# A change to a kernel

A Trainium2 kernel in raw Bass. Each change is traced through the code before it is run; then its result is given, and at the end why.

## The inputs

The reference program's inputs, by name, type and shape:

~~~text
x: float32 [32, 256, 128]
L0_tok_filt: float32 [8, 128]
L0_tok_W_k: float32 [1024, 64]
L0_tok_b_k: float32 [64]
L0_attn_Wq: float32 [64, 64]
L0_attn_bq: float32 [64]
L0_attn_Wk: float32 [64, 64]
L0_attn_bk: float32 [64]
L0_attn_Wv: float32 [64, 64]
L0_attn_bv: float32 [64]
L0_attn_Wo: float32 [64, 64]
L0_attn_bo: float32 [64]
L0_ffn_Wg: float32 [64, 8]
L0_ffn_bg: float32 [8]
L0_ffn_bias: float32 [8]
L0_ffn_W1: float32 [8, 64, 128]
L0_ffn_b1: float32 [8, 128]
L0_ffn_W2: float32 [8, 128, 64]
L0_ffn_b2: float32 [8, 64]
~~~

## The kernel

This version passes the check below. Parts that the changes do not touch are left out, as marked.

~~~python
from contextlib import ExitStack
import numpy as np
import concourse.bass as bass
from concourse import mybir
F32 = mybir.dt.float32
F32R = mybir.dt.float32r
U32 = mybir.dt.uint32
ALU = mybir.AluOpType
ACT = mybir.ActivationFunctionType
AX = mybir.AxisListType
SEQS, LEN, DIN = 32, 256, 128
TAPS, D = 8, 64
WIN = LEN - TAPS
HALF = WIN // 2
PAIR = 2
GROUPS = SEQS // PAIR
TOK = PAIR * WIN
EXPERTS, HID = 8, 128
EPAIRS = EXPERTS // 2
CHUNKS = 2 * PAIR
VCOLS = PAIR * D + 4
EPS = 1e-5
EXP_LN_SET = 6
KSCALE = D ** -0.5
HTAPS = TAPS // 2
SPAN = WIN + HTAPS
C_BTOK, C_BQ, C_BK, C_BO, C_B1, C_B2, C_FILT, C_BV = 0, 1, 2, 3, 4, 12, 16, 24
# ... lines 28 to 32 left out
def audio_tower(nc, xt, wtok, cols, const, wqk, wv, wot, rows, bdg, w1, w2, out, weights_dram):
    ctx = ExitStack()
    with ctx:
        def sb(name, shape, dt=F32):
            return ctx.enter_context(nc.sbuf_tensor(name, shape, dt))
        def bank(name):
            return ctx.enter_context(nc.psum_tensor(name, [128, 512], F32))
        def sem(name):
            return ctx.enter_context(nc.semaphore(name))
        wtok_sb = sb("wtok_sb", [128, TAPS, D])
        wconv = sb("wconv", [128, HTAPS, 2, D])
        wconv_hi = sb("wconv_hi", [128, HTAPS, 2 * D], F32R)
        wconv_lo = sb("wconv_lo", [128, HTAPS, 2 * D], F32R)
# ... lines 46 to 58 stand in the diff
        wval = sb("wval", [128, VCOLS])
        bval = sb("bval", [128, VCOLS])
        wg_sb = sb("wg_sb", [128, 2 * EXPERTS])
        w1_sb = sb("w1_sb", [128, EXPERTS, HID])
        w1_hi = sb("w1_hi", [128, EXPERTS, HID], F32R)
        w1_lo = sb("w1_lo", [128, EXPERTS, HID], F32R)
# ... lines 65 to 69 left out
        x_sb = [sb(f"x{i}", [128, PAIR, LEN]) for i in range(2)]
        x_hi = sb("x_hi", [128, PAIR, LEN], F32R)
        x_lo = sb("x_lo", [128, PAIR, LEN], F32R)
        late = sb("late", [D, PAIR, WIN])
        hsum = sb("hsum", [128, WIN])
        h = [sb(f"h{i}", [128, WIN]) for i in range(2)]
        h2 = [sb(f"h2_{i}", [128, WIN]) for i in range(2)]
        sq = [sb(f"sq{i}", [128, WIN]) for i in range(2)]
        lnv = [sb(f"lnv{i}", [128, WIN]) for i in range(2)]
# ... lines 79 to 88 stand in the diff
        nmax = sb("nmax", [128, PAIR, 2])
        psum_p = sb("psum_p", [128, PAIR, 2])
        rsum = sb("rsum", [128, PAIR, 2])
        rmask = sb("rmask", [128, PAIR, 2])
        p_sb = [sb(f"p{b}", [128, 2, WIN]) for b in range(PAIR)]
        pt_sb = [sb(f"pt{b}", [128, 2, WIN]) for b in range(PAIR)]
# ... lines 95 to 106 left out
        cw1 = sb("cw1", [128, CHUNKS, EXPERTS])
        cw2 = sb("cw2", [128, CHUNKS, EXPERTS])
        cw = sb("cw", [128, EXPERTS, CHUNKS])
        ct_sb = sb("ct_sb", [CHUNKS * EXPERTS, HALF])
        cb = sb("cb", [128, EPAIRS, TOK])
# ... lines 112 to 118 stand in the diff
        bank_b = bank("bank_b")
        par_conv = sem("par_conv")
        par_const = sem("par_const")
        par_attn = sem("par_attn")
        par_moe = sem("par_moe")
# ... lines 124 to 126 left out
        set_dve = sem("set_dve")
# ... lines 128 to 143 left out
        xn2_ready = sem("xn2_ready")
        thi = sem("thi")
        tlo = sem("tlo")
        xhi = sem("xhi")
        xlo = sem("xlo")
# ... lines 149 to 155 stand in the diff
        mask_ready = sem("mask_ready")
        sc_done = sem("sc_done")
        nmax_ready = sem("nmax_ready")
        ex_ready = sem("ex_ready")
        rs_ready = sem("rs_ready")
# ... lines 161 to 167 left out
        topk = sem("topk")
# ... lines 169 to 174 left out
        l1_done = sem("l1_done")
        hid_ready = [sem("hid_even"), sem("hid_odd")]
        y_done = sem("y_done")
# ... lines 178 to 183 left out
        TOPK = 10
        def after(eng, s, value):
            if not isinstance(value, int) or value > 0:
                eng.wait_ge(s, value)
        def hold(eng, s, value):
            eng.wait_ge(s, value)
            eng.sem_inc(passed, 1)
        def after_hold(eng, s, value):
            if not isinstance(value, int) or value > 0:
                hold(eng, s, value)
        def run(iteration, eng):
# ... lines 195 to 197 left out
            iteration(1, 1, True, True, True, True, False)
            with eng.Fori(0, (GROUPS - 4) // 2) as i:
                iteration(i * 2 + 2, 0, True, True, True, True, True)
                iteration(i * 2 + 3, 1, True, True, True, True, True)
            iteration(GROUPS - 2, 0, False, True, True, True, True)
# ... lines 203 to 212 stand in the diff
                after(eng, fin_done, m)
                eng.tensor_tensor(total[:, :], acc[0][:, :], acc[1][:, :], ALU.add).then_inc(sum_ready, 1)
            else:
                eng.wait_ge(sum_ready, 3 * m + p - 1)
                eng.tensor_tensor(total[:, :], total[:, :], acc[p % 2][:, :], ALU.add).then_inc(sum_ready, 1)
        block = ctx.enter_context(nc.Block())
        @block.sync
        def _(sp):
            sp.dma_start(wtok_sb[:, :, :], wtok).then_inc(par_conv, 16)
            sp.dma_start(cst[:, :], const).then_inc(par_const, 16)
            for dst, src in ((wqk_sb[0:D, :], wqk), (wqk_sb[D:128, :], wqk), (wv_sb[:, :], wv), (wot_sb[:, :], wot),
                             (row[:, :], rows)):
                sp.dma_start(dst, src).then_inc(par_attn, 16)
            for dst, src in ((w1_sb[0:D, :, :], w1), (w1_sb[D:128, :, :], w1), (w2_sb[:, :, :], w2),
                             (wg_sb[:, :], bdg)):
                sp.dma_start(dst, src).then_inc(par_moe, 16)
            def store_weights(m):
                hold(sp, ct_ready, m + 1)
                for half in range(2):
                    after_hold(sp, cb_in[half], 32 * m)
                sp.dma_start(weights_dram.rearrange("e (j t) -> (e j) t", j=CHUNKS),
                             ct_sb[:, :]).then_inc(ct_stored, 16)
            def spread(m, half):
                if half == 0:
                    hold(sp, ct_stored, 16 * m + 16)
                    after_hold(sp, acc_ready, 4 * m)
                for s in range(2):
                    src = weights_dram.rearrange("(p s) t -> s p t", s=2)[s:s + 1, 2 * half:2 * half + 2, :]
                    sp.dma_start(cb[s * D:s * D + D, 2 * half:2 * half + 2, :],
                                 src.to_broadcast([D, 2, TOK])).then_inc(cb_in[half], 16)
            def iteration(t, odd, d_, c_, n_, m_, f_):
                d, c, m, f = t + 2, t + 1, t - 1, t - 2
                if d_:
                    after_hold(sp, xh_ready, d - 1)
                    after_hold(sp, xl_ready, d - 1)
                    if not (isinstance(t, int) and d == 0):
                        sp.dma_start(x_sb[odd][:, :, :], xt[d]).then_inc(x_in[odd], 16)
                if m_:
                    store_weights(m)
                if f_:
                    hold(sp, out_ready, f + 1)
                    sp.dma_start(out[f], h2[odd][:, :]).then_inc(o_out[odd], 16)
# ... lines 255 to 263 stand in the diff
        @block.gpsimd
        def _(pool):
            pool.memset(eps[:, :], EPS).then_inc(set_pool, 1)
            def scale(n, b):
                pool.wait_ge(rm_ready, 2 * n + b + 1)
                pool.tensor_tensor(p_sb[b][0:HALF, :, :], p_sb[b][0:HALF, :, :],
                                   rmask[0:HALF, b, :].unsqueeze(2).to_broadcast([HALF, 2, WIN]),
                                   ALU.mult).then_inc(p_ready, 1)
            def iteration(t, odd, d_, c_, n_, m_, f_):
                d, n, m, f = t + 2, t, t - 1, t - 2
                if f_:
                    add(pool, f, 2)
                if n_:
                    scale(n, 0)
                    scale(n, 1)
                if d_:
                    pool.wait_ge(xh_ready, d + 1)
                    pool.tensor_tensor(x_lo[:, :, :], x_sb[odd][:, :, :], x_hi[:, :, :].bitcast(F32),
                                       ALU.subtract).then_inc(xl_ready, 1)
                if m_:
                    add(pool, m, 1)
            run(iteration, pool)
        @block.scalar
        def _(act):
# ... lines 288 to 290 left out
            act.dma_start(col[:, :], cols).then_inc(par_conv, 16)
            act.dma_start(x_sb[0][:, :, :], xt[0]).then_inc(x_in[0], 16)
            def exps(n, b):
                act.wait_ge(nmax_ready, 2 * n + b + 1)
                after(act, pt_done, 2 * n + b - 1)
                after(act, rs_ready, 2 * n + b - 1)
                for i in range(2):
                    last = act.activation(p_sb[b][0:HALF, i, :], bank_s[b][0:HALF, i * WIN:(i + 1) * WIN], ACT.Exp,
                                          bias=nmax[0:HALF, b, i:i + 1], accum_out=psum_p[0:HALF, b, i:i + 1])
                last.then_inc(ex_ready, 1)
            def relu(m, e):
# ... lines 302 to 308 stand in the diff
                after(act, var[which], g)
                act.activation(sq[which][:, :], src[:, 0:WIN], ACT.Square).then_inc(sqr[which], 1)
            def rsqrt(g, which, src, used):
                act.wait_ge(var[which], g + 1)
                act.activation(lnv[which][:, :], src[:, WIN:2 * WIN], ACT.Ln, bias=eps[:, :]).then_inc(lnd[which], 1)
# ... lines 314 to 322 stand in the diff
                act.activation(pt_sb[b][0:HALF, :, :], bank_s[b][0:HALF, 0:TOK].rearrange("p (a b) -> p a b", a=2),
                               ACT.Copy).then_inc(pt_ready, 1)
            def later_taps(c):
                act.wait_ge(conv_done, c + 1)
                after(act, hsum_ready, c)
                act.activation(late[:, :, :],
                               bank_a[D:128, 0:PAIR * SPAN].rearrange("p (a b) -> p a b", a=PAIR)[:, :, HTAPS:SPAN],
# ... lines 330 to 339 stand in the diff
                d, c, n, m = t + 2, t + 1, t, t - 1
                if m_:
                    relu(m, 1)
                if n_:
# ... lines 344 to 387 stand in the diff
                    relu(n, 0)
                if d_:
                    square(d, 0, bank_b)
                if c_:
                    exps(c, 0)
            run(iteration, act)
        @block.vector
        def _(dve):
            dve.memset(warm[:, :], 0.0).then_inc(warm_ready, 1)
            dve.wait_ge(par_conv, 16 * N_CONV)
            dve.tensor_tensor(wconv[:, :, :, :], wtok_sb[:, :, :].rearrange("p (s f) k -> p f s k", s=2),
                              col[:, C_FILT:C_FILT + TAPS].rearrange("p (s f) -> p f s", s=2).unsqueeze(3)
                              .to_broadcast([128, HTAPS, 2, D]), ALU.mult).then_inc(set_conv, 1)
            dve.wait_ge(set_conv, 1)
            wide_w = wconv[:, :, :, :].rearrange("p f s k -> p f (s k)")
            dve.tensor_copy(wconv_hi[:, :, :], wide_w).then_inc(set_conv, 1)
            dve.wait_ge(set_conv, 2)
            dve.tensor_tensor(wconv_lo[:, :, :], wide_w, wconv_hi[:, :, :].bitcast(F32),
# ... lines 406 to 421 stand in the diff
                    dve.tensor_copy(wval[rows_j, 130 + j:131 + j], wqk_sb[rows_j, D:D + 1])
                dve.tensor_tensor(gbias[:, :], row[:, R_BG:R_BG + 32], row[:, R_BIAS:R_BIAS + 32], ALU.add)
                dve.tensor_copy(bval[:, PAIR * D:VCOLS], row[:, R_QK0:R_QK0 + 4]).then_inc(set_dve, 1)
            def value_weights():
                dve.wait_ge(set_pe, 1)
                for b in range(PAIR):
                    rows_b = slice(b * D, b * D + D)
                    dve.tensor_copy(wval[rows_b, b * D:b * D + D], bank_y[0][rows_b, 0:D])
                    last = dve.tensor_copy(bval[:, b * D:b * D + D], bank_y[0][:, D:2 * D])
                last.then_inc(set_dve, 1)
# ... lines 432 to 446 stand in the diff
                after(dve, sum_ready, 3 * m + (-1, 0, 1, 1)[p])
                dve.scalar_tensor_tensor(out=acc[p % 2][:, :], in0=bank_y[p % 2][:, 0:TOK],
# ... lines 449 to 455 stand in the diff
            def recip(n, b):
                dve.wait_ge(ex_ready, 2 * n + b + 1)
                after(dve, p_ready, 2 * n + b - 1)
                dve.reciprocal(rsum[0:HALF, b, :], psum_p[0:HALF, b, :]).then_inc(rs_ready, 1)
                dve.wait_ge(rs_ready, 2 * n + b + 1)
                dve.wait_ge(mask_ready, n + 1)
                dve.tensor_tensor(rmask[0:HALF, b, :], rsum[0:HALF, b, :], mask[0:HALF, :, b],
                                  ALU.mult).then_inc(rm_ready, 1)
            T = slice(0, HALF)
            def by_chunk(a):
                return a.rearrange("p (a b) -> p a b", a=CHUNKS)
            def wide(a):
                return a.unsqueeze(2).to_broadcast([HALF, CHUNKS, EXPERTS])
            def seen(m, k):
                dve.wait_ge(topk, TOPK * m + k)
            def logits(m):
                dve.wait_ge(gate_done, m + 1)
                dve.tensor_tensor(lg[T, :, :].rearrange("p (b i) e -> p i b e", b=PAIR),
                                  bank_s[0][T, 0:CHUNKS * EXPERTS].rearrange("p (i b e) -> p i b e", i=2, b=PAIR),
                                  gbias[T, :].rearrange("p (i b e) -> p i b e", i=2, b=PAIR), ALU.add).then_inc(topk, 1)
            def largest(m):
                hold(dve, topk, TOPK * m + 1)
                for j in range(CHUNKS):
                    last = dve.max(top[T, j, :], lg[T, j, :])
                last.then_inc(topk, 1)
            def difference(m):
                seen(m, 2)
                dve.tensor_tensor(dlt[T, :], top[T, :, 1], top[T, :, 0], ALU.subtract).then_inc(dlt_ready, 1)
            def indices(m):
                for j in range(CHUNKS):
                    last = dve.max_index(topi[T, j, :], top[T, j, :], lg[T, j, :])
                last.then_inc(topk, 1)
            def denominator(m):
                seen(m, 3)
                dve.tensor_copy(topf[T, :, :], topi[T, :, 0:2]).then_inc(topk, 1)
                dve.wait_ge(eg_ready, m + 1)
                dve.tensor_scalar(den[T, :], eg[T, :], 1.0, None, ALU.add).then_inc(topk, 1)
            def one_hot(m):
                iota = by_chunk(row[T, R_IOTA:R_IOTA + 32])
                seen(m, 5)
                dve.reciprocal(gw1[T, :], den[T, :]).then_inc(topk, 1)
                dve.tensor_tensor(oh1[T, :, :], iota, wide(topf[T, :, 0]), ALU.is_equal)
                dve.tensor_tensor(oh2[T, :, :], iota, wide(topf[T, :, 1]), ALU.is_equal).then_inc(topk, 1)
            def weights(m):
                seen(m, 6)
                dve.tensor_tensor(gw2[T, :], eg[T, :], gw1[T, :], ALU.mult).then_inc(topk, 1)
                seen(m, 7)
                dve.tensor_tensor(cw1[T, :, :], oh1[T, :, :], wide(gw1[T, :]), ALU.mult)
            def second_weight(m):
                seen(m, 8)
                dve.tensor_tensor(cw2[T, :, :], oh2[T, :, :], wide(gw2[T, :]), ALU.mult).then_inc(topk, 1)
            def both_weights(m):
                seen(m, 9)
                after(dve, ct_done, m)
                dve.tensor_tensor(cw[T, :, :].rearrange("p e j -> p j e"), cw1[T, :, :], cw2[T, :, :],
                                  ALU.add).then_inc(topk, 1)
            def both_taps(c):
                dve.wait_ge(late_ready, c + 1)
                after(dve, h_ready, c)
                for b in range(PAIR):
                    last = dve.tensor_tensor(hsum[b * D:b * D + D, :], bank_a[0:D, b * SPAN:b * SPAN + WIN],
                                             late[:, b, :], ALU.add)
                last.then_inc(hsum_ready, 1)
            def keep_weights(m):
                dve.wait_ge(ct_done, m + 1)
                after(dve, ct_stored, 16 * m)
                dve.tensor_copy(ct_sb[:, :], bank_a[0:CHUNKS * EXPERTS, WIN:WIN + HALF]).then_inc(ct_ready, 1)
            def normalise(c):
                dve.wait_ge(rsd[0], c + 1)
                after(dve, v_done, c)
                after(dve, tlo, c)
                dve.tensor_tensor(xn[:, :], bank_b[:, 0:WIN], rstd[0][:, :], ALU.mult).then_inc(xn_ready, 1)
            def normalise_2(n):
                dve.wait_ge(rsd[1], n + 1)
                after(dve, gate_done, n)
                after(dve, xlo, n)
                dve.tensor_tensor(xn2[:, :], bank_s[0][:, 0:WIN], rstd[1][:, :], ALU.mult).then_inc(xn2_ready, 1)
            def keep_values(c):
                dve.wait_ge(v_done, c + 1)
                after(dve, pv_done, c)
                dve.tensor_tensor(v_sb[0:HALF, :, :],
                                  bank_s[1][0:HALF, 0:2 * VCOLS].rearrange("p (a b) -> p a b", a=2),
                                  bval[0:HALF, :].unsqueeze(1).to_broadcast([HALF, 2, VCOLS]),
# ... lines 539 to 551 stand in the diff
                dve.tensor_scalar(kmask[0:HALF, :, :], v_sb[0:HALF, :, 130:132], 0.0, None,
                                  ALU.not_equal).then_inc(kmask_ready, 1)
                dve.wait_ge(kmask_ready, c + 1)
                dve.scalar_tensor_tensor(out=mask[0:HALF, :, :], in0=v_sb[0:HALF, :, 128:130], scalar=0.0,
                                         in1=kmask[0:HALF, :, :], op0=ALU.not_equal,
                                         op1=ALU.mult).then_inc(mask_ready, 1)
            def iteration(t, odd, d_, c_, n_, m_, f_):
# ... lines 559 to 561 left out
                if m_:
                    keep_weights(m)
                if f_:
                    add(dve, f, 3)
                if n_:
                    recip(n, 1)
                if c_:
                    normalise(c)
                if f_:
                    dve.wait_ge(fin_done, f + 1)
# ... lines 572 to 578 stand in the diff
                    dve.wait_ge(pv_done, n + 1)
                    after(dve, o_out[odd], 8 * (n - odd))
                    dve.scalar_tensor_tensor(out=h2[odd][:, :], in0=bank_s[0][:, 0:WIN], scalar=col[:, C_BO:C_BO + 1],
                                             in1=h[odd][:, :], op0=ALU.add, op1=ALU.add).then_inc(h2_ready, 1)
                if c_:
# ... lines 584 to 587 left out
                if m_:
                    weigh(m, 0)
                    weigh(m, 1)
                if c_:
                    keep_values(c)
                if n_:
                    normalise_2(n)
                if c_:
                    masks(c)
                if d_:
                    both_taps(d)
                    if isinstance(t, int) and d == 0:
                        attention_parameters()
# ... lines 601 to 607 stand in the diff
                if c_:
                    rowmax(c, 0)
                if n_:
                    denominator(n)
                if m_:
                    weigh(m, 2)
                if n_:
                    one_hot(n)
                if c_:
                    rowmax(c, 1)
                if n_:
                    weights(n)
                    second_weight(n)
                if c_:
                    recip(c, 0)
                if n_:
# ... lines 624 to 626 left out
        def _(pe):
            def bounded(groups):
                return min(groups, GROUPS) if isinstance(groups, int) else groups
            def conv(c, steps):
                passes = [(w, x, j) for w, x in ((wconv_hi, x_hi), (wconv_lo, x_hi), (wconv_hi, x_lo))
                          for j in range(HTAPS)]
                for k in steps:
                    w, x, j = passes[k]
                    if k == 0:
                        pe.wait_ge(xh_ready, c + 1)
                        after(pe, hsum_ready, c)
                        after(pe, ct_ready, c - 2)
                        after(pe, out_ready, c - 3)
                    if isinstance(c, int) and c == 0 and k == HTAPS:
                        pe.wait_ge(set_conv, 3)
                    if k == 2 * HTAPS:
                        pe.wait_ge(xl_ready, c + 1)
                    last = pe.matmul(bank_a[:, 0:PAIR * SPAN].rearrange("p (a b) -> p a b", a=PAIR), w[:, j, :],
# ... lines 645 to 662 stand in the diff
                for j in range(2):
                    for i in range(2):
                        at = j * WIN + i * HALF
                        last = pe.transpose(bank_s[b][0:HALF, at:at + HALF],
                                            p_sb[b][0:HALF, i, j * HALF:(j + 1) * HALF], ident[0:HALF, 0:HALF])
                last.then_inc(pt_done, 1)
            def turn_weights(m):
                pe.wait_ge(topk, TOPK * m + TOPK)
                pe.wait_ge(hsum_ready, bounded(m + 3))
                if isinstance(m, int) and m + 2 >= GROUPS:
                    pe.wait_ge(ct_ready, m)
                pe.transpose(bank_a[0:CHUNKS * EXPERTS, WIN:WIN + HALF], cw[0:HALF, :, :].rearrange("p e j -> p (e j)"),
                             ident[0:HALF, 0:HALF]).then_inc(ct_done, 1)
            def hidden(m, par, e):
# ... lines 677 to 686 stand in the diff
                after(pe, acc_ready, 4 * m + p - 1)
                for s in range(2):
                    last = pe.matmul(bank_y[p % 2][s * D:s * D + D, 0:TOK], w2_sb[:, 2 * p + s, :],
                                     hid[2 * (p % 2) + s][:, :], start=True, stop=True)
                last.then_inc(y_done, 1)
            def centre(g, which, dst, src):
                pe.matmul(dst[:, 0:WIN], center, src[:, :], start=True, stop=True).then_inc(cen[which], 1)
            def variance(g, which, dst):
                pe.wait_ge(sqr[which], g + 1)
# ... lines 696 to 708 stand in the diff
                pe.wait_ge(hsum_ready, bounded(f + 4))
                pe.wait_ge(ct_ready, bounded(f + 2))
                if isinstance(f, int) and f + 3 >= GROUPS:
                    pe.wait_ge(out_ready, f)
                for b in range(PAIR):
                    last = pe.matmul(bank_a[b * D:b * D + D, 0:WIN], fold, total[:, b * WIN:(b + 1) * WIN],
                                     start=True, stop=True)
                last.then_inc(fin_done, 1)
            def first_centre(c, par):
# ... lines 718 to 720 left out
                after(pe, qkl_ready, 2 * c)
                centre(c, 0, bank_b, h[par])
            def attend(n):
                pe.wait_ge(pt_ready, 2 * n + 2)
                for j in range(2):
                    for b in range(PAIR):
                        last = pe.matmul(bank_s[0][b * D:b * D + D, 0:WIN], v_sb[0:HALF, j, b * D:b * D + D],
                                         pt_sb[b][0:HALF, j, :], start=(j == 0), stop=(j == 1))
                last.then_inc(pv_done, 1)
# ... lines 730 to 740 stand in the diff
                    last = pe.matmul(bank_s[1][0:HALF, i * VCOLS:(i + 1) * VCOLS], xn[:, i * HALF:(i + 1) * HALF],
                                     wval[:, :], start=True, stop=True)
                last.then_inc(v_done, 1)
            def iteration(t, odd, d_, c_, n_, m_, f_):
                d, c, n, m, f = t + 2, t + 1, t, t - 1, t - 2
# ... lines 746 to 753 stand in the diff
                    expert_out(f, 3)
                if c_:
# ... lines 756 to 773 stand in the diff
                if c_:
                    if isinstance(t, int) and c == 0:
                        parameter_products()
# ... lines 777 to 815 stand in the diff
def constants():
    half = np.arange(128) // D
    same = (half[:, None] == half[None, :]).astype(np.float32)
    eye = np.eye(128, dtype=np.float32)
# ... lines 820 to 824 left out
def kernel(x, L0_tok_filt, L0_tok_W_k, L0_tok_b_k, L0_attn_Wq, L0_attn_bq, L0_attn_Wk, L0_attn_bk, L0_attn_Wv,
# ... lines 826 to 846 left out
    arrays = {
        "xt": a["x"].reshape(GROUPS, PAIR, LEN, DIN).transpose(0, 3, 1, 2),
# ... lines 849 to 862 left out
    out = nc.dram_tensor("out", [GROUPS, 128, WIN], F32, kind="ExternalOutput").ap()
    weights_dram = nc.dram_tensor("weights", [EXPERTS, TOK], F32).ap()
    audio_tower(nc, *aps, out, weights_dram)
    r = run_bass_kernel_spmd(nc, [arrays], core_ids=[0])
    return r.results[0]["out"].reshape(SEQS, D, WIN).transpose(0, 2, 1)
~~~

## The check

Each version is built for the chip and then run in the instruction-level simulator with its race detector on. The run must end, and the outputs must be finite and agree with the reference within bounds. A version can fail by a data race, a semaphore race, a deadlock, NaN or inf, wrong values, a read of memory that it has not written, or a refusal by the build. The simulator fills memory that was never written with NaN and refuses most reads of bytes that still belong to an earlier tile. The race detector takes semaphore waits and drains, with what follows from them, as order. Queue order serves between TensorE's matmuls and transposes, except in the row-tile case below; on another engine it does not order a compute instruction's write after an earlier compute instruction's read, whatever the distance. It also counts as data races, when nothing orders them, two engines on one PSUM bank and 32-partition quadrant, reads included; two matmuls from different row tiles of one tiling mode into one bank and quadrant; and two Pool instructions in which different Q7 cores both read or both write the same 16 partitions, the cores being counted from each operand's start partition. A wait on an engine's compute instruction covers its earlier compute instructions. Most reads of SBUF or PSUM bytes last written under another tensor's name are refused, padding included.

## Change 1, to the kernel above

~~~diff
--- before.py
+++ after.py
@@ -46,13 +46,13 @@
         col = sb("col", [128, NCOLS])
         row = sb("row", [128, NROWS])
         cst = sb("cst", [128, NCONST])
-        bqk = sb("bqk", [128, 1])
+        bks = sb("bks", [128, 1])
         eps = sb("eps", [128, 1])
         warm = sb("warm", [128, 128])
         wqk_sb = sb("wqk_sb", [128, 2 * D])
-        wqk_s = sb("wqk_s", [128, 2 * D])
-        wqk_hi = sb("wqk_hi", [128, 2 * D], F32R)
-        wqk_lo = sb("wqk_lo", [128, 2 * D], F32R)
+        wqk_d = sb("wqk_d", [128, 2, 128])
+        wqk_hi = sb("wqk_hi", [128, 2, 128], F32R)
+        wqk_lo = sb("wqk_lo", [128, 2, 128], F32R)
         wv_sb = sb("wv_sb", [D, D])
         wot_sb = sb("wot_sb", [D, D])
         bv_wide = sb("bv_wide", [D, 128])
@@ -79,10 +79,14 @@
         rstd = [sb(f"rstd{i}", [128, WIN]) for i in range(2)]
         xn = sb("xn", [128, WIN])
         xn2 = sb("xn2", [128, WIN])
-        ts = sb("ts", [128, TOK], F32R)
-        xs = [sb(f"xs{i}", [128, TOK], F32R) for i in range(2)]
-        qs = sb("qs", [128, TOK], F32R)
-        kk = sb("kk", [128, 2, TOK], F32R)
+        xn_hi = sb("xn_hi", [128, WIN], F32R)
+        xn_lo = sb("xn_lo", [128, WIN], F32R)
+        xs_hi = [sb(f"xs_hi{i}", [128, WIN], F32R) for i in range(2)]
+        xs_lo = [sb(f"xs_lo{i}", [128, WIN], F32R) for i in range(2)]
+        q_hi = sb("q_hi", [128, WIN], F32R)
+        q_lo = sb("q_lo", [128, WIN], F32R)
+        k_hi = sb("k_hi", [128, WIN], F32R)
+        k_lo = sb("k_lo", [128, WIN], F32R)
         v_sb = sb("v_sb", [128, 2, VCOLS])
         kmask = sb("kmask", [128, 2, PAIR])
         mask = sb("mask", [128, 2, PAIR])
@@ -112,7 +116,7 @@
         hid = [sb(f"hid{i}", [128, TOK]) for i in range(4)]
         acc = [sb(f"acc{i}", [128, TOK]) for i in range(2)]
         total = sb("total", [128, TOK])
-        bank_h = [bank("bank_h0"), bank("bank_h1")]
+        bank_h = ctx.enter_context(nc.psum_tensor("bank_h", [128, PAIR, 512], F32))
         bank_y = [bank("bank_y0"), bank("bank_y1")]
         bank_s = [bank("bank_s0"), bank("bank_s1")]
         bank_a = bank("bank_a")
@@ -149,7 +153,6 @@
         qk_done = sem("qk_done")
         qkh_ready = sem("qkh_ready")
         qkl_ready = sem("qkl_ready")
-        k_copied = sem("k_copied")
         v_done = sem("v_done")
         v_ready = sem("v_ready")
         kmask_ready = sem("kmask_ready")
@@ -203,10 +206,8 @@
             iteration(GROUPS - 1, 1, False, False, True, True, True)
             iteration(GROUPS, 0, False, False, False, True, True)
             iteration(GROUPS + 1, 1, False, False, False, False, True)
-        def low_parts(eng, dst, src):
-            eng.tensor_tensor(dst[D:128, 0:WIN], src[0:D, :], dst[0:D, 0:WIN].bitcast(F32), ALU.subtract)
-            return eng.tensor_tensor(dst[0:D, WIN:TOK], src[D:128, :], dst[D:128, WIN:TOK].bitcast(F32),
-                                     ALU.subtract)
+        def of_seq(b):
+            return slice(b * D, b * D + D)
         def add(eng, m, p):
             eng.wait_ge(acc_ready, 4 * m + p + 1)
             if p == 1:
@@ -255,9 +256,6 @@
                 if m_:
                     spread(m, 0)
                     spread(m, 1)
-                if c_:
-                    hold(sp, qkl_ready, 2 * c + 2)
-                    sp.dma_start(kk[0:D, :, :].bitcast(F32), kk[D:128, :, :].bitcast(F32)).then_inc(k_copied, 16)
             run(iteration, sp)
             for i in range(2):
                 sp.wait_ge(o_out[i], 16 * GROUPS // 2)
@@ -302,7 +300,8 @@
                 p, s = e // 2, e % 2
                 act.wait_ge(l1_done, 8 * m + e + 1)
                 after(act, y_done, 4 * m + p - 1)
-                act.activation(hid[2 * (p % 2) + s][:, :], bank_h[s][:, 0:TOK], ACT.Relu,
+                act.activation(hid[2 * (p % 2) + s][:, :].rearrange("p (b t) -> p b t", b=PAIR),
+                               bank_h[:, :, 0:WIN], ACT.Relu,
                                bias=col[:, C_B1 + e:C_B1 + e + 1]).then_inc(hid_ready[s], 1)
             def square(g, which, src):
                 act.wait_ge(cen[which], g + 1)
@@ -314,9 +313,6 @@
                 act.wait_ge(lnd[which], g + 1)
                 after(act, used, g)
                 act.activation(rstd[which][:, :], lnv[which][:, :], ACT.Exp, scale=-0.5).then_inc(rsd[which], 1)
-            def high_parts(dst, src):
-                act.activation(dst[0:D, 0:WIN], src[0:D, :], ACT.Copy)
-                return act.activation(dst[D:128, WIN:TOK], src[D:128, :], ACT.Copy)
             def turned(n, b):
                 act.wait_ge(pt_done, 2 * n + b + 1)
                 after(act, pv_done, n)
@@ -330,10 +326,9 @@
                                ACT.Identity, bias=col[D:128, C_BTOK:C_BTOK + 1]).then_inc(late_ready, 1)
             def high_queries_keys(c):
                 act.wait_ge(qk_done, c + 1)
-                after(act, sc_done, 2 * c)
-                act.activation(qs[0:D, :], bank_b[0:D, 0:TOK], ACT.Identity, bias=bqk[0:D, :])
-                act.activation(kk[D:128, 0, :], bank_b[D:128, 0:TOK], ACT.Identity,
-                               bias=bqk[D:128, :]).then_inc(qkh_ready, 1)
+                after(act, sc_done, c)
+                act.activation(q_hi[:, :], bank_b[:, 0:WIN], ACT.Identity, bias=col[:, C_BQ:C_BQ + 1])
+                act.activation(k_hi[:, :], bank_b[:, WIN:TOK], ACT.Identity, bias=bks[:, :]).then_inc(qkh_ready, 1)
             act.wait_ge(par_conv, 16 * N_CONV)
             act.wait_ge(set_pool, 1)
             def iteration(t, odd, d_, c_, n_, m_, f_):
@@ -344,44 +339,46 @@
                     exps(n, 1)
                 if m_:
                     relu(m, 2)
-                    relu(m, 3)
                 if c_:
                     rsqrt(c, 0, bank_b, xn_ready)
                 if d_:
                     act.wait_ge(x_in[odd], 8 * (d - odd) + 16)
                     after(act, conv_done, d)
                     act.activation(x_hi[:, :, :], x_sb[odd][:, :, :], ACT.Copy).then_inc(xh_ready, 1)
+                if n_:
+                    turned(n, 0)
+                if m_:
+                    relu(m, 3)
                 if c_:
                     act.wait_ge(xn_ready, c + 1)
                     after(act, qk_done, c)
-                    high_parts(ts, xn).then_inc(thi, 1)
-                if n_:
-                    turned(n, 0)
+                    act.activation(xn_hi[:, :], xn[:, :], ACT.Copy).then_inc(thi, 1)
+                if n_:
                     turned(n, 1)
                 if m_:
                     relu(m, 4)
                 if c_:
                     high_queries_keys(c)
+                if m_:
+                    relu(m, 5)
                 if n_:
                     square(n, 1, bank_s[0])
                 if m_:
-                    relu(m, 5)
+                    relu(m, 6)
                 if n_:
                     rsqrt(n, 1, bank_s[0], xn2_ready)
+                if m_:
+                    relu(m, 7)
                 if d_:
                     later_taps(d)
                 if n_:
                     act.wait_ge(xn2_ready, n + 1)
                     after(act, l1_done, 8 * (n - 1))
-                    high_parts(xs[odd], xn2).then_inc(xhi, 1)
-                if m_:
-                    relu(m, 6)
+                    act.activation(xs_hi[odd][:, :], xn2[:, :], ACT.Copy).then_inc(xhi, 1)
                 if d_:
                     act.wait_ge(hsum_ready, d + 1)
                     after(act, h2_ready, d - 1)
                     act.activation(h[odd][:, :], hsum[:, :], ACT.Relu).then_inc(h_ready, 1)
-                if m_:
-                    relu(m, 7)
                 if n_:
                     act.wait_ge(dlt_ready, n + 1)
                     act.activation(eg[0:HALF, :], dlt[0:HALF, :], ACT.Exp).then_inc(eg_ready, 1)
@@ -406,16 +403,20 @@
                               ALU.subtract).then_inc(set_conv, 1)
             def attention_parameters():
                 dve.wait_ge(par_attn, 16 * N_ATTN)
-                dve.tensor_copy(bqk[0:D, :], col[0:D, C_BQ:C_BQ + 1])
-                dve.tensor_scalar(bqk[D:128, :], col[D:128, C_BK:C_BK + 1], KSCALE, None, ALU.mult)
+                dve.tensor_scalar(bks[:, :], col[:, C_BK:C_BK + 1], KSCALE, None, ALU.mult)
+                dve.memset(wqk_d[:, :, :], 0.0).then_inc(set_dve, 1)
+                dve.wait_ge(set_dve, 1)
                 dve.tensor_copy(bv_wide[:, :], col[0:D, C_BV:C_BV + 1].to_broadcast([D, 128]))
-                dve.tensor_copy(wqk_s[:, 0:D], wqk_sb[:, 0:D])
-                dve.tensor_scalar(wqk_s[:, D:], wqk_sb[:, D:], KSCALE, None, ALU.mult).then_inc(set_dve, 1)
-                dve.wait_ge(set_dve, 1)
-                dve.tensor_copy(wqk_hi[:, :], wqk_s[:, :])
+                for b in range(PAIR):
+                    dve.tensor_copy(wqk_d[of_seq(b), 0, of_seq(b)], wqk_sb[of_seq(b), 0:D])
+                    last = dve.tensor_scalar(wqk_d[of_seq(b), 1, of_seq(b)], wqk_sb[of_seq(b), D:], KSCALE, None,
+                                             ALU.mult)
+                last.then_inc(set_dve, 1)
+                dve.wait_ge(set_dve, 2)
+                dve.tensor_copy(wqk_hi[:, :, :], wqk_d[:, :, :])
                 dve.memset(wval[:, :], 0.0).then_inc(set_dve, 1)
-                dve.wait_ge(set_dve, 2)
-                dve.tensor_tensor(wqk_lo[:, :], wqk_s[:, :], wqk_hi[:, :].bitcast(F32), ALU.subtract)
+                dve.wait_ge(set_dve, 3)
+                dve.tensor_tensor(wqk_lo[:, :, :], wqk_d[:, :, :], wqk_hi[:, :, :].bitcast(F32), ALU.subtract)
                 for j in range(2):
                     rows_j = slice(j * D, j * D + D)
                     dve.tensor_copy(wval[rows_j, 128 + j:129 + j], wqk_sb[rows_j, 0:1])
@@ -432,15 +433,9 @@
             def expert_parameters():
                 dve.wait_ge(par_moe, 16 * N_MOE)
                 dve.tensor_copy(w1_hi[:, :, :], w1_sb[:, :, :]).then_inc(set_dve, 1)
-                dve.wait_ge(set_dve, 5)
+                dve.wait_ge(set_dve, 6)
                 dve.tensor_tensor(w1_lo[:, :, :], w1_sb[:, :, :], w1_hi[:, :, :].bitcast(F32),
                                   ALU.subtract).then_inc(set_dve, 1)
-            def relu(m, e):
-                p, s = e // 2, e % 2
-                dve.wait_ge(l1_done, 8 * m + e + 1)
-                after(dve, y_done, 4 * m + p - 1)
-                dve.tensor_scalar(hid[2 * (p % 2) + s][:, :], bank_h[s][:, 0:TOK],
-                                  col[:, C_B1 + e:C_B1 + e + 1], 0.0, ALU.add, ALU.max).then_inc(hid_ready[s], 1)
             def weigh(m, p):
                 dve.wait_ge(y_done, 4 * m + p + 1)
                 dve.wait_ge(cb_in[p // 2], 32 * m + 32)
@@ -449,7 +444,7 @@
                                          scalar=col[:, C_B2 + p:C_B2 + p + 1], in1=cb[:, p, :], op0=ALU.add,
                                          op1=ALU.mult).then_inc(acc_ready, 1)
             def rowmax(n, b):
-                dve.wait_ge(sc_done, 2 * n + b + 1)
+                dve.wait_ge(sc_done, n + 1)
                 after(dve, ex_ready, 2 * n + b - 1)
                 dve.tensor_reduce(nmax[0:HALF, b, :], bank_s[b][0:HALF, 0:TOK].rearrange("p (a b) -> p a b", a=2),
                                   AX.X, ALU.max, negate=True).then_inc(nmax_ready, 1)
@@ -539,13 +534,13 @@
                                   ALU.add).then_inc(v_ready, 1)
             def low_queries(c):
                 dve.wait_ge(qkh_ready, c + 1)
-                dve.scalar_tensor_tensor(out=qs[D:128, :], in0=bank_b[0:D, 0:TOK], scalar=bqk[0:D, :],
-                                         in1=qs[0:D, :].bitcast(F32), op0=ALU.add,
+                dve.scalar_tensor_tensor(out=q_lo[:, :], in0=bank_b[:, 0:WIN], scalar=col[:, C_BQ:C_BQ + 1],
+                                         in1=q_hi[:, :].bitcast(F32), op0=ALU.add,
                                          op1=ALU.subtract).then_inc(qkl_ready, 1)
             def low_keys(c):
                 dve.wait_ge(qkh_ready, c + 1)
-                dve.scalar_tensor_tensor(out=kk[D:128, 1, :], in0=bank_b[D:128, 0:TOK], scalar=bqk[D:128, :],
-                                         in1=kk[D:128, 0, :].bitcast(F32), op0=ALU.add,
+                dve.scalar_tensor_tensor(out=k_lo[:, :], in0=bank_b[:, WIN:TOK], scalar=bks[:, :],
+                                         in1=k_hi[:, :].bitcast(F32), op0=ALU.add,
                                          op1=ALU.subtract).then_inc(qkl_ready, 1)
             def masks(c):
                 dve.wait_ge(v_ready, c + 1)
@@ -572,7 +567,8 @@
                     dve.tensor_tensor(h2[odd][:, :], bank_a[:, 0:WIN], h2[odd][:, :], ALU.add).then_inc(out_ready, 1)
                 if c_:
                     dve.wait_ge(thi, c + 1)
-                    low_parts(dve, ts, xn).then_inc(tlo, 1)
+                    dve.tensor_tensor(xn_lo[:, :], xn[:, :], xn_hi[:, :].bitcast(F32),
+                                      ALU.subtract).then_inc(tlo, 1)
                     if isinstance(t, int) and c == 0:
                         value_weights()
                 if n_:
@@ -601,7 +597,8 @@
                 if n_:
                     logits(n)
                     dve.wait_ge(xhi, n + 1)
-                    low_parts(dve, xs[odd], xn2).then_inc(xlo, 1)
+                    dve.tensor_tensor(xs_lo[odd][:, :], xn2[:, :], xs_hi[odd][:, :].bitcast(F32),
+                                      ALU.subtract).then_inc(xlo, 1)
                     largest(n)
                     difference(n)
                     indices(n)
@@ -645,18 +642,17 @@
                                      x[:, :, j:j + SPAN], start=(k == 0), stop=(k == len(passes) - 1))
                 if len(passes) - 1 in steps:
                     last.then_inc(conv_done, 1)
-            def scores(n, b):
-                pe.wait_ge(k_copied, 16 * n + 16)
+            def scores(n):
                 pe.wait_ge(qkl_ready, 2 * n + 2)
-                if b == 0:
-                    after(pe, topk, TOPK * (n - 1) + 1)
-                else:
-                    pe.wait_ge(v_ready, n + 1)
+                pe.wait_ge(v_ready, n + 1)
+                after(pe, topk, TOPK * (n - 1) + 1)
+                parts = ((q_hi, k_hi), (q_hi, k_lo), (q_lo, k_hi))
                 for i in range(2):
-                    for part in range(2):
-                        last = pe.matmul(bank_s[b][0:HALF, i * WIN:(i + 1) * WIN],
-                                         qs[:, b * WIN + i * HALF:b * WIN + (i + 1) * HALF],
-                                         kk[:, part, b * WIN:(b + 1) * WIN], start=(part == 0), stop=(part == 1))
+                    for k, (q, key) in enumerate(parts):
+                        for b in range(PAIR):
+                            last = pe.matmul(bank_s[b][0:HALF, i * WIN:(i + 1) * WIN],
+                                             q[of_seq(b), i * HALF:(i + 1) * HALF], key[of_seq(b), :],
+                                             start=(k == 0), stop=(k == len(parts) - 1))
                 last.then_inc(sc_done, 1)
             def turn_p(n, b):
                 pe.wait_ge(p_ready, 2 * n + b + 1)
@@ -677,10 +673,13 @@
                 if e == 0:
                     pe.wait_ge(xhi, m + 1)
                     pe.wait_ge(xlo, m + 1)
-                after(pe, hid_ready[e % 2], 4 * m + e // 2)
-                pe.matmul(bank_h[e % 2][:, 0:TOK], w1_hi[:, e, :], xs[par][:, :], start=True, stop=False)
-                pe.matmul(bank_h[e % 2][:, 0:TOK], w1_lo[:, e, :], xs[par][:, :], start=False,
-                          stop=True).then_inc(l1_done, 1)
+                after(pe, hid_ready[(e - 1) % 2], 4 * m + (e + 1) // 2)
+                parts = ((w1_hi, xs_hi), (w1_hi, xs_lo), (w1_lo, xs_hi))
+                for k, (w, xp) in enumerate(parts):
+                    for b in range(PAIR):
+                        last = pe.matmul(bank_h[:, b, 0:WIN], w[of_seq(b), e, :], xp[par][of_seq(b), :],
+                                         start=(k == 0), stop=(k == len(parts) - 1))
+                last.then_inc(l1_done, 1)
             def expert_out(m, p):
                 pe.wait_ge(hid_ready[0], 4 * m + p + 1)
                 pe.wait_ge(hid_ready[1], 4 * m + p + 1)
@@ -696,13 +695,13 @@
                 pe.matmul(dst[:, WIN:2 * WIN], meanof, sq[which][:, :], start=True, stop=True).then_inc(var[which], 1)
             def parameter_products():
                 pe.wait_ge(par_attn, 16 * N_ATTN)
-                pe.wait_ge(set_dve, 3)
+                pe.wait_ge(set_dve, 4)
                 for b in range(PAIR):
                     pe.matmul(bank_y[0][b * D:b * D + D, 0:D], wv_sb[:, :], wot_sb[:, :], start=True, stop=True)
                 pe.matmul(bank_y[0][:, D:2 * D], bv_wide[:, :], wot_sb[:, :], start=True, stop=True).then_inc(set_pe, 1)
             pe.wait_ge(warm_ready, 1)
             for _ in range(WARMUP):
-                pe.matmul(bank_h[0][:, 0:128], warm[:, :], warm[:, :], start=True, stop=True)
+                pe.matmul(bank_h[:, 0, 0:128], warm[:, :], warm[:, :], start=True, stop=True)
             pe.wait_ge(set_conv, 2)
             def fold_halves(f):
                 pe.wait_ge(sum_ready, 3 * f + 3)
@@ -730,11 +729,15 @@
             def queries_keys(c):
                 pe.wait_ge(thi, c + 1)
                 pe.wait_ge(tlo, c + 1)
-                pe.matmul(bank_b[:, 0:TOK], wqk_hi[:, :], ts[:, :], start=True, stop=False)
-                pe.matmul(bank_b[:, 0:TOK], wqk_lo[:, :], ts[:, :], start=False, stop=True).then_inc(qk_done, 1)
+                parts = ((wqk_hi, xn_hi), (wqk_lo, xn_hi), (wqk_hi, xn_lo))
+                for which in range(2):
+                    for k, (w, xp) in enumerate(parts):
+                        last = pe.matmul(bank_b[:, which * WIN:(which + 1) * WIN], w[:, which, :], xp[:, :],
+                                         start=(k == 0), stop=(k == len(parts) - 1))
+                last.then_inc(qk_done, 1)
             def values(c):
                 if isinstance(c, int) and c == 0:
-                    pe.wait_ge(set_dve, 4)
+                    pe.wait_ge(set_dve, 5)
                 pe.wait_ge(xn_ready, c + 1)
                 after(pe, pt_ready, 2 * c)
                 for i in range(2):
@@ -746,8 +749,6 @@
                 even = 1 - odd
                 if c_:
                     first_centre(c, even)
-                if n_:
-                    scores(n, 1)
                 if m_:
                     hidden(m, even, 1)
                 if f_:
@@ -756,18 +757,18 @@
                     variance(c, 0, bank_b)
                 if m_:
                     hidden(m, even, 2)
-                    hidden(m, even, 3)
                     turn_weights(m)
                     expert_out(m, 0)
                 if n_:
                     turn_p(n, 0)
+                if m_:
+                    hidden(m, even, 3)
                 if f_:
                     fold_halves(f)
+                if n_:
+                    turn_p(n, 1)
                 if m_:
                     expert_out(m, 1)
-                if n_:
-                    turn_p(n, 1)
-                if m_:
                     hidden(m, even, 4)
                 if d_:
                     conv(d, range(0, 2))
@@ -777,39 +778,37 @@
                     queries_keys(c)
                 if n_:
                     attend(n)
-                if d_:
-                    conv(d, range(2, 4))
                 if m_:
                     hidden(m, even, 5)
                 if d_:
-                    conv(d, range(4, 6))
+                    conv(d, range(2, 6))
                 if n_:
                     pe.wait_ge(h2_ready, n + 1)
                     centre(n, 1, bank_s[0], h2[odd])
+                if m_:
+                    hidden(m, even, 6)
                 if d_:
                     conv(d, range(6, 10))
                 if n_:
                     variance(n, 1, bank_s[0])
                 if c_:
                     values(c)
+                if m_:
+                    expert_out(m, 2)
+                    hidden(m, even, 7)
                 if d_:
                     conv(d, range(10, 12))
-                if m_:
-                    hidden(m, even, 6)
-                    hidden(m, even, 7)
                 if n_:
                     pe.wait_ge(xn2_ready, n + 1)
                     if isinstance(t, int) and n == 0:
                         pe.wait_ge(par_moe, 16 * N_MOE)
-                        pe.wait_ge(set_dve, 6)
+                        pe.wait_ge(set_dve, 7)
                     for i in range(2):
                         last = pe.matmul(bank_s[0][0:HALF, i * 16:i * 16 + 16], xn2[:, i * HALF:(i + 1) * HALF],
                                          wg_sb[:, :], start=True, stop=True)
                     last.then_inc(gate_done, 1)
-                if m_:
-                    expert_out(m, 2)
-                if c_:
-                    scores(c, 0)
+                if c_:
+                    scores(c)
                 if n_:
                     hidden(n, odd, 0)
             run(iteration, pe)
~~~

### Trace

1. Hunks in order.
- Buffers: `bqk`→`bks`; `wqk_s/hi/lo` become [128,2,128] (`wqk_d`, `wqk_hi`, `wqk_lo`).
- `ts`, `xs`, `qs`, `kk` become separate `_hi`/`_lo` tensors of [128,WIN].
- PSUM: `bank_h` is one [128,2,512] tensor.
- `k_copied`, SP's key copy and `low_parts` go; `of_seq` arrives.
- ACT: `relu` reads both banks; `high_parts` goes; `high_queries_keys` takes full height; the ReLUs, `turned` and the high copies are reordered.
- DVE: `attention_parameters` gains one `set_dve` count; its own `relu` goes; `rowmax` waits `sc_done` n+1; low parts are plain subtractions.
- PE: `scores` once per group with row tiles; `hidden` with row tiles; `queries_keys` with six matmuls; `set_dve` thresholds raised; order changed.

2. Sizes. WIN=248, HALF=124, TOK=496, GROUPS=16. Removed activations: 1984+3968+1984+3968=11904 bytes a partition; added: ten of 992=9920. The weights grow by 1536. SBUF falls slightly. PSUM: 2+2+2+1+1 = 8 banks. `bank_h` is the first PSUM allocation printed, and its rows of 512 floats are one bank each. No matmul leaves a bank, since `bank_h[:, b, 0:WIN]` is 992 bytes. One ACT read over two banks is allowed: the Trainium skill, under Advanced Engine Details, says one instruction may read several PSUM banks.

3. Row tiles. `hidden` takes `w[of_seq(b), e, :]` and `xp[par][of_seq(b), :]`, K=64 at rows 0 and 64. Can both tiles write one bank? b=0 writes `bank_h[:,0]`, b=1 writes `bank_h[:,1]`, for every part and every e. In `scores`, b=0 writes `bank_s[0]` and b=1 `bank_s[1]`. Row tile 64 thus never meets row tile 0 in a bank. `attend`, transposes, `values` and the gate on those banks contract 124 or 128 rows, another mode. Both operands start at the same partition.

4. Accumulation. The PSUM page of the Trainium skill says a `first_mm` clears the bits of its whole bank and quadrants, not the data. In `scores`, each bank finishes its three parts for i=0 before i=1 starts. `queries_keys` finishes `which`=0 before `which`=1 starts. `hidden` interleaves groups only over different banks. No open sum is cleared.

5. `bank_h` reuse. `after(pe, hid_ready[(e - 1) % 2], 4 * m + (e + 1) // 2)`: e=0 asks odd ≥4m, met by the previous group's e=7; e=1 asks even ≥4m+1 (e=0); e=2 asks odd ≥4m+1 (e=1); e=7 asks even ≥4m+4 (e=6). Each names exactly the preceding ReLU, so overwriting is ordered. `relu` waits `y_done` 4m+p-1, which frees the `hid` pair used by p-2.

6. `set_dve` counts: memset of `wqk_d` 1, diagonal copies 2, `wval` memset 3, `bval` 4, `value_weights` 5, `w1_hi` 6, `w1_lo` 7. Waits: 1 before the diagonal copies, 2 before `wqk_hi`, 3 before `wqk_lo` and the `wval` copies, 4 in `parameter_products`, 5 in `values`, 6 in `expert_parameters`, 7 at the gate. All agree. The call line of `expert_parameters` is left out; the old counts 4, 5, 6 had the same order. ACT's read of `bks` follows `qk_done`, after PE's wait for 4.

7. Does `col` hold BQ in rows 64–127 and BK in rows 0–63? The old reads were `col[0:D, C_BQ...]` and `col[D:128, C_BK...]`; the host lines are left out. The DMA fills every row, so nothing is unwritten. The old code took BK and BTOK at the upper half and BV at the lower, and BO and B2 over all 128, which fits vectors repeated twice, but no printed line proves it. This stays a residual risk.

8. Values. `wqk_d` is block diagonal, so `bank_b[64b+j, t]` is the query of sequence b, and columns WIN:TOK its key, with `KSCALE` in both key weight and `bks`. `wqk_sb` and `w1_sb` are loaded into both halves. `scores` contracts rows of b only. The parts hi·hi, hi·lo, lo·hi drop lo·lo, as `conv` already does; the loss is second order in the rounding.

9. Reuse of the split buffers. `xn_hi` waits `qk_done` c; `xn_lo` follows through `thi`. `xs_hi[odd]` waits `l1_done` 8(n-1), all reads of group n-2; `xs_lo` follows through `xhi`. `q_hi` and `k_hi` wait `sc_done` c, meaning scores of c-1, which now increments once a group; `q_lo` and `k_lo` follow through `qkh_ready`. PE's `qkl_ready` 2n+2 covers all four. With the key DMA gone, no reader of `k_copied` remains in the printed lines. SP's removed `hold` also drops one increment of `passed`; no printed line waits on `passed`.

10. `scores(c)` on `bank_s`. For bank 0, `topk` ≥10(c-1)+1 is `logits` of the preceding group, the last reader of the gate; ACT's `rsqrt` read of that bank precedes `xn2_ready`, on which the gate waited. For bank 1, `v_ready` covers `keep_values`, and `values` waited `pt_ready` 2c for ACT's `turned`. At c=0 the `topk` bound is negative and skipped. `turn_p` overwrites only after `p_ready`, which follows `exps`.

11. Deadlock, a middle trip. PE: `hidden` 1, 2, `turn_p` 0, `hidden` 3, fold, `turn_p` 1, `expert_out` 1, `hidden` 4, queries, attend, 5, centre, 6, variance, values, `expert_out` 2, 7, conv end, gate, scores, next 0. ACT: ReLU 1, `exps` 1, 2, `rsqrt`, `x_hi`, `turned` 0, 3, `xn_hi`, `turned` 1, 4, queries, 5, square, 6, `rsqrt`, 7, taps.
- `hidden` 3 needs ReLU 2, before `turned` 0; ReLU 3 needs `turn_p` 0, issued earlier.
- `expert_out` 1 needs ReLU 3, which does not need `turn_p` 1.
- ReLU 4 needs `xn_hi`, so DVE `normalise`. That sits before DVE's `fin_done` wait, and the add feeding fold precedes it.
- `hidden` 6 needs ReLU 5, after `qk_done`; square needs centre, issued earlier.
- `variance` needs square, ahead of ReLU 6. `hidden` 7 needs ReLU 6, ahead of `rsqrt`.

12. The moved `expert_out(m, 2)` waits ReLUs 4 and 5 and `acc_ready` 4m+1, that is `weigh(m, 0)`. DVE reaches it after `h2` and the query/key work, needing `attend` and earlier PE work plus `cb_in`. SP's `spread` needs `acc_ready` 4m, `ct_stored` and `out_ready` f+1, all from earlier work; the call of `weigh(f, 3)` is left out. No cycle appears.

13. Trip ends. ReLU(n,0) needs `hidden(n, 0)`, which follows `scores(c)`; scores needs `logits(n)` and so `later_taps`, after ReLU 7, already possible. ACT's `square(d, 0)` needs next trip's `first_centre`, ahead of `hidden` 1. `exps(c, 0)` needs `rowmax`, after scores. In the last trips only `m_` and `f_` run and the ReLU chain stands alone. GROUPS-1 has `c_` false, so scores end at group 15.

14. Operand legality. `low_queries` and `low_keys` take one PSUM and one SBUF tensor, all starting at partition 0. The wqk copies start input and output at the same quadrant. F32R operands are written by ACT or DVE as F32R before use. The Trainium skill notes only that float32r forces col_grp; outputs here span 124 or 128 columns, so that does not bite.

15. Weighing. The riskiest new access is the pair of row tiles in `hidden` and `scores`; the index b in `bank_h[:, b, 0:WIN]` and `bank_s[b]` closes it. The unproved point is the layout of `col`, whose other uses favour full height. The forecast is a pass.

Verdict before the run: it passes the check (chance of passing: 84 in 100).

### Result

The version passed the check. It also gave the right result on a Trainium2 chip.

## Why change 1 passed

A near version failed with a data race:

~~~text
PsumBankConflict: PSUM bank conflict (core 0): DVE READ(bank_b) and the earlier Activation READ(bank_b) both use PSUM bank 7, partitions 0-31, and nothing orders them: the earlier instruction is Activation instruction #12 and engine DVE is only synchronized with Activation instructions through #11.
Prior Instruction I-392 : ACT Activation out=[dt.float32r@k_hi_set:[[248, 128], [1, 248]]] in=[dt.float32@bank_b_set+248:[[512, 128], [1, 248]], dt.float32@bks_set:[[1, 128], [1, 1]], 1, 0] func=ActivationFunctionType.Identity  update:S[qkh_ready]++1
[cut]
~~~

From that version to this one (the hunks that bear on the fault; 12 others are left out):

~~~diff
--- before.py
+++ after.py
@@ -330,6 +328,5 @@
                 act.wait_ge(qk_done, c + 1)
                 after(act, sc_done, c)
-                act.activation(q_hi[:, :], bank_b[:, 0:WIN], ACT.Identity,
-                               bias=col[:, C_BQ:C_BQ + 1]).then_inc(qkh_ready, 1)
+                act.activation(q_hi[:, :], bank_b[:, 0:WIN], ACT.Identity, bias=col[:, C_BQ:C_BQ + 1])
                 act.activation(k_hi[:, :], bank_b[:, WIN:TOK], ACT.Identity, bias=bks[:, :]).then_inc(qkh_ready, 1)
             act.wait_ge(par_conv, 16 * N_CONV)
@@ -535,10 +534,10 @@
                                   ALU.add).then_inc(v_ready, 1)
             def low_queries(c):
-                dve.wait_ge(qkh_ready, 2 * c + 1)
+                dve.wait_ge(qkh_ready, c + 1)
                 dve.scalar_tensor_tensor(out=q_lo[:, :], in0=bank_b[:, 0:WIN], scalar=col[:, C_BQ:C_BQ + 1],
                                          in1=q_hi[:, :].bitcast(F32), op0=ALU.add,
                                          op1=ALU.subtract).then_inc(qkl_ready, 1)
             def low_keys(c):
-                dve.wait_ge(qkh_ready, 2 * c + 2)
+                dve.wait_ge(qkh_ready, c + 1)
                 dve.scalar_tensor_tensor(out=k_lo[:, :], in0=bank_b[:, WIN:TOK], scalar=bks[:, :],
                                          in1=k_hi[:, :].bitcast(F32), op0=ALU.add,
~~~

The easiest place to break is `bank_b`. After the change, ACT reads it twice in `high_queries_keys` (`bank_b[:, 0:WIN]`, then `bank_b[:, WIN:TOK]`), and DVE reads it in `low_queries` and `low_keys`, all at full height. Disjoint columns do not help: the stated check counts two engines on one bank and quadrant as a data race, reads included.

Here only the second activation, into `k_hi`, carries `.then_inc(qkh_ready, 1)`. DVE waits `qkh_ready` at `c + 1`, and a wait on an engine's compute instruction covers its earlier compute instructions, so both ACT reads are over before either DVE read.

The near version incremented after each activation, and `low_queries` waited `2 * c + 1`, which the `q_hi` activation alone meets. The message fits: DVE is synchronized through Activation #11, while #12, I-392, is the read for `k_hi`. The DVE read is cut off; it is likely that of `low_queries`.

The kernel before the change also incremented once, but its ACT reads were split into rows `0:D` and `D:128`; full height makes the single late increment matter for the query read too. The PSUM page reports this ACT/DVE read pair raising `PSUM_COLLISION` on trn2, reads returning wrong data. The near version on a chip: not run.

The trace in hindsight. The outcome was right, but the place the near run exposes was not tested. Step 9 says "`q_lo` and `k_lo` follow through `qkh_ready`", which concerns SBUF reuse; no step asks whether DVE's read of `bank_b` can meet ACT's second read. Steps 3, 5 and 10 do close the row-tile, `bank_h` and `bank_s` risks.

Step 7 is false in "BO and B2 over all 128, which fits vectors repeated twice": a B2 column serves experts 2p and 2p+1, by `w2_sb[:, 2 * p + s, :]`, so it need not repeat. Step 14 is false in "notes only that float32r forces col_grp": the DMA page also gives its cast rule. Its "written by ACT or DVE" holds for the changed F32R operands, but Pool writes `x_lo`.

The right values ease step 7's doubt about BQ but cannot settle BK, which adds one constant to all of a query's scores and cancels in the softmax; steps 6 and 12 leaned on left-out calls.

To carry over. When operands split by partition halves become full height, recheck which PSUM bank and quadrant two engines now share, reads included. Whatever orders them (a wait, or what follows from waits and drains) must cover the other engine's last earlier access to that bank and quadrant, not just the one that produced the operand.
